# A change to a kernel

A Trainium2 kernel in raw Bass. Each change is traced through the code before it is run; then its result is given, and at the end why.

## The inputs

From the reference program:

~~~python
kernel_name = 'mk_macaron_d2_jaxref_r8_0cad33'
~~~

The reference program's inputs, by name, type and shape:

~~~text
L0_attn_x: float32 [4, 256, 512]
L0_attn_wq: float32 [512, 512]
L0_attn_wk: float32 [512, 128]
L0_attn_wv: float32 [512, 128]
L0_attn_wo: float32 [512, 512]
L0_ffn_gate_w: float32 [8, 512]
L0_ffn_base_w: float32 [512, 512]
L0_ffn_base_b: float32 [512]
L0_ffn_lora_A: float32 [8, 16, 512]
L0_ffn_lora_B: float32 [8, 512, 16]
L1_attn_in_proj_w: float32 [18560, 512]
L1_attn_conv_w: float32 [10240, 1, 4]
L1_attn_conv_b: float32 [10240]
L1_attn_dt_bias: float32 [128]
L1_attn_D: float32 [128]
L1_attn_norm_w: float32 [8192]
L1_attn_out_proj_w: float32 [512, 8192]
L1_ffn_W_gate: float32 [1376, 512]
L1_ffn_W_up: float32 [1376, 512]
L1_ffn_W_down: float32 [512, 1376]
~~~

## The kernel

This version passes the check below. Parts that the changes do not touch are left out, as marked.

~~~python
from contextlib import ExitStack
import numpy as np
import concourse.bass as bass
from concourse import mybir
ALU = mybir.AluOpType
ACT = mybir.ActivationFunctionType
F32 = mybir.dt.float32
F32R = mybir.dt.float32r
BF16 = mybir.dt.bfloat16
AX = mybir.AxisListType
P = 128
B, S, D = 4, 256, 512
KC = D // P
NT = B * S // P
# ... lines 15 to 18 left out
NH, NKV, HD = 32, 8, 16
NQKV = (NH + 2 * NKV) * HD
F = 1376
NF = -(-F // P)
MH, MP, NG, NST = 128, 64, 8, 128
# ... lines 24 to 26 left out
SLOTA, SLOTB = 6, 4
# ... lines 28 to 35 left out
def build(nc, x_in, w0_in, b0_in, lb_in, wqkv_in, wo_in, fa_in, fb_in, ma_in, mb_in, dtw_in, chp_in, cst_in, out):
    ctx = ExitStack()
    top = [-(-nc.sbuf_base // 64) * 64]
    def place(name, shape, dt, at=None):
        size = int(np.prod(shape[1:])) * (2 if dt == BF16 else 4)
        where = top[0] if at is None else at
        t = nc.alloc_sbuf_tensor_at(name, shape, dt, offset=where)
        if at is None:
            top[0] += -(-size // 32) * 32
# ... lines 45 to 56 stand in the diff
    slotA_at = top[0]
    wAh = place("wAh", [P, SLOTA, 512], F32R)
    wAl = place("wAl", [P, SLOTA, 512], F32R)
    slotB_at = top[0]
    wBh = place("wBh", [P, SLOTB, 512], F32R)
    wBl = place("wBl", [P, SLOTB, 512], F32R)
    rawA = place("rawA", [P, SLOTA, 512], F32, slotA_at + SLOTA * 512 * 4)
    rawB = place("rawB", [P, SLOTB, 512], F32, slotB_at + SLOTB * 512 * 4)
    region = top[0]
    wqh = place("wqh", [P, KC, NQKV], F32R, slotA_at)
    wql = place("wql", [P, KC, NQKV], F32R, slotA_at + KC * NQKV * 4)
    woh = place("woh", [P, KC, D], F32R, slotB_at)
    wol = place("wol", [P, KC, D], F32R, slotB_at + KC * D * 4)
    oT_at = top[0]
    worh = place("wo_raw", [P, KC, D], F32)
# ... lines 72 to 74 left out
    w0h = place("w0h", [P, KC, W0], F32R)
    w0l = place("w0l", [P, KC, W0], F32R)
# ... lines 77 to 88 left out
    vv = place("vv", [P, NT, NKV, 3 * HD], F32)
# ... lines 90 to 92 left out
    w0raw = place("w0raw", [P, KC, W0], F32, kT_at)
# ... lines 94 to 112 left out
    def head_bank(k, t):
        if k == 2 and t < 2:
            return 3 + t
        if k == 3 and t in (2, 3):
            return (4, 7)[t - 2]
        return 1
# ... lines 119 to 128 left out
    wqraw = place("wqraw", [P, KC, NQKV], F32, wq_at)
# ... lines 130 to 175 left out
    ps = ctx.enter_context(nc.psum_tensor("ps", [P, 8, 512], F32))
# ... lines 177 to 181 left out
    def sem(name):
        return ctx.enter_context(nc.semaphore(name))
    x_in_s = [sem(f"x_loaded{t}") for t in range(NT)]
    cst_in_s = sem("constants_loaded")
    chp_s = sem("params_loaded")
    w0_s = [sem(f"w0_loaded{kc}") for kc in range(KC)]
    lb_s, wq_s, wo_s, b0_s = (sem(n) for n in ("lb_loaded", "wqkv_loaded", "wo_loaded", "b0_loaded"))
    wres_hi, wres_lo = sem("resident_hi"), sem("resident_lo")
    w0_hi, w0_lo = sem("w0_hi"), sem("w0_lo")
    const_b = sem("bf16_constants")
    pads = sem("pads_cleared")
    x_new = sem("x_tile_updated")
    ln_var, ln_rstd, ln_norm, ln_tp, ln_hi, ln_lo = (
        sem(n) for n in ("ln_variance", "ln_rstd", "ln_normalized", "ln_transposed", "ln_hi", "ln_lo"))
    dve_step = sem("dve_step")
    act_step = sem("act_step")
    l0_bias, l0_mm, l0_max, l0_exp, l0_lw = (sem(n) for n in ("l0_bias", "l0_products", "l0_max", "l0_exp", "l0_lw"))
    l0_lwt, l0_lwhi, l0_lwlo, l0_lora = (sem(n) for n in ("l0_lw_transposed", "l0_lw_hi", "l0_lw_lo", "l0_lora"))
    a_proj, a_v, a_rope, a_qkt, a_qt, a_kt = (
        sem(n) for n in ("a_projected", "a_v_ready", "a_rope_ready", "a_qk_transposed", "a_qT_ready", "a_kT_ready"))
    a_qh, a_ql, a_kh, a_kl, a_pt2, a_tr2 = (
        sem(n) for n in ("a_q_hi", "a_q_lo", "a_k_hi", "a_k_lo", "a_probsT_second_ready", "a_second_transposed"))
    a_s, a_nm, a_exp, a_rc, a_p, a_tr, a_pt, a_pv, a_ohi, a_olo, a_o = (
        sem(n) for n in ("a_scores", "a_negmax", "a_exp", "a_recip", "a_probs", "a_probs_transposed", "a_probsT_ready",
                         "a_pv", "a_out_hi", "a_out_lo", "a_out_projected"))
    rawA_s = [sem(f"rawA_loaded{i}") for i in range(SLOTA)]
    rawB_s = [sem(f"rawB_loaded{i}") for i in range(SLOTB)]
    A_hi, A_lo, B_hi, B_lo = (sem(n) for n in ("wA_hi", "wA_lo", "wB_hi", "wB_lo"))
    f_gu, f_g, f_h, f_hh, f_hl = (
        sem(n) for n in ("f_gate_up", "f_silu", "f_hidden", "f_hidden_hi", "f_hidden_lo"))
    m_dtp, m_dts, m_dtd, m_dtt, m_dA, m_cst, m_csf, m_end, m_u, m_wdt, m_erow, m_ctt, m_ctok, m_scr = (
        sem(n) for n in ("m_dt_product", "m_dt_act", "m_dt_ready", "m_dt_transposed", "m_dA", "m_cumsum", "m_cs_ready",
                         "m_to_chunk_end", "m_chunk_end_decay", "m_end_weights", "m_start_decay", "m_cs_transposed",
                         "m_cs_tokens", "m_scratch_written"))
    m_dttok = sem("m_dt_tokens")
    m_in, m_acc, m_tap, m_conv, m_gate = (
        sem(n) for n in ("m_in_product", "m_conv_start", "m_conv_taps", "m_conv_silu", "m_gate_silu"))
    m_cb, m_cbm, m_exp, m_s, m_tr, m_xdt = (
        sem(n) for n in ("m_cb_product", "m_cb_masked", "m_exp", "m_s", "m_x_transposed", "m_xdt"))
    m_rows = [sem(f"m_rows_loaded{i}") for i in range(2)]
    m_y, m_yx, m_yg, m_yhi, m_ylo, m_sq, m_ss, m_out, m_osum = (
        sem(n) for n in ("m_y", "m_y_skip", "m_y_gated", "m_y_hi", "m_y_lo", "m_sq", "m_sumsq", "m_out_product",
                         "m_out_summed"))
# ... lines 225 to 230 stand in the diff
    m_rstd = sem("m_rstd")
    m_var = sem("m_mean_square")
    ln_shift = sem("ln_shift")
    m_par = sem("m_params")
    out_s = sem("out_stored")
    XB = [0, 0, 8, 16, 24, 24 + NT * NG]
    A0M = 2 * 2 * NF
# ... lines 238 to 240 left out
    B0G = 2 * NF
# ... lines 242 to 244 left out
    OB = 2 * NF
    DN = [0, OB + NT * NG * TPG // 2]
# ... lines 247 to 254 left out
    def ln_tile(k, t):
        return (k, t) if t < NT else (k + 1, t - NT)
    def ln_steps(i, k):
        steps = {1 + j: (k, AHEAD + j) for j in range(NT - AHEAD)}
        if i == 0:
            steps.update({NF + 2 + j: (k + 1, j) for j in range(AHEAD)})
# ... lines 261 to 296 left out
    def after_slot_fill(n, ring):
        return 16 * (n // ring + 1)
    @block.sync
    def _(sp):
# ... lines 301 to 309 stand in the diff
        sp.dma_start(chp[:, :], chp_in).then_inc(chp_s, 16)
        sp.dma_start(wqraw[:, :, :], wqkv_in).then_inc(wq_s, 16)
        sp.dma_start(worh[:, :, :], wo_in).then_inc(wo_s, 16)
        def load_A(n, src, g=0, per=0):
            slot, m = n % SLOTA, n - SLOTA
            if g == 0 and A0G <= m < A0G + 4:
                sp.wait_ge(m_in, chunk_count(0, 2 * (m - A0G) + 1))
            elif A0G <= m and n < A0F + SLOTA:
                sp.wait_ge(m_in, g * (2 * per) + 2 * (m - A0G) + 2)
            elif m == A0M:
                sp.wait_ge(m_dtp, 2)
            elif m >= 0:
                sp.wait_ge(f_gu, m + 1 if m < A0M else 4 * NF + m - A0F + 1)
            sp.dma_start(rawA[:, slot, :], src).then_inc(rawA_s[slot], 16)
        def load_B(n, src, g=0, per=0):
            slot, m = n % SLOTB, n - SLOTB
            if m >= B0F:
                sp.wait_ge(m_out, DN[1] + m - B0F + 1)
            elif m >= B0G or per:
                sp.wait_ge(m_out, g * (NT * per // 2) + OB + NT * ((m - B0G) // 2 + 1))
            elif m >= 0:
                sp.wait_ge(m_out, m + 1)
            sp.dma_start(rawB[:, slot, :], src).then_inc(rawB_s[slot], 16)
        def swiglu_loads(a0, b0, first):
            if first:
                sp.wait_ge(a_o, NT)
            else:
                for u in range(4):
                    load_A(a0 + u, fa_in[u // 2, u % 2])
            for h in range(2):
                for f in range(NF):
                    for u in range(2):
                        n = (h * NF + f) * 2 + u
                        if first or n >= 4:
                            load_A(a0 + n, fa_in[f, u])
                    load_B(b0 + h * NF + f, fb_in[f])
# ... lines 346 to 351 left out
        def mamba_rows(v, g):
            k = g * TPG + v
            if not (isinstance(k, int) and k < 2):
                sp.wait_ge(m_y, 2 * (k - 1) + FREE)
            h = slice(2 * k, 2 * k + 2) if isinstance(k, int) else bass.ds(2 * k, 2)
            sp.dma_start(eb[:, v % 2, :, :, :], scr[h].partition_broadcast(P)).then_inc(m_rows[v % 2], 16)
        def step(v, g, last=False):
# ... lines 359 to 370 left out
        def first_rows(p):
            rows, last = slice(4 * p, 4 * p + 4), slice(4 * p + 1, 4 * p + 4, 2)
            sp.wait_ge(m_csf, p + 1)
            sp.dma_start(scr[:, rows, :], csf[:, rows, :]).then_inc(m_scr, 16)
            sp.wait_ge(m_scr, 16 * (p + 1))
            sp.dma_start(eb[:, 0, :, rows, :], scr[0:2, rows, :].partition_broadcast(P)).then_inc(m_first[p], 16)
            for h in range(2):
                sp.dma_start(eb[:, 0, h, NT + 2 * p:NT + 2 * p + 2, :],
# ... lines 379 to 384 left out
        sp.dma_start(eb[:, 1, :, 0:NT, :], scr[2:4, 0:NT, :].partition_broadcast(P)).then_inc(m_rows[1], 16)
        for h in range(2):
            sp.dma_start(eb[:, 1, h, NT:NT + B, :],
# ... lines 388 to 390 left out
        sp.wait_ge(m_erow, 1)
        sp.dma_start(scr[:, NT:NT + B, :], erow[:, :, :]).then_inc(m_scr, 16)
        sp.wait_ge(m_scr, 48)
# ... lines 394 to 401 left out
        for t in range(NT):
            sp.wait_ge(x_new, XB[5] + NT + t + 1)
            sp.dma_start(ot[:, t, :], x[:, t, :]).then_inc(out_s, 16)
        sp.wait_ge(out_s, 16 * NT)
    @block.gpsimd
    def _(pool):
        nc.gpsimd.memset(vv[:, :, :, :], 0.0).then_inc(pads, 1)
        def layer_rstd(k, t):
            pool.wait_ge(ln_var, 8 * k + t + 1)
            s = t % 2
            nc.gpsimd.tensor_tensor(brs[:, s:s + 1], brs[:, s:s + 1], cst[:, C_POW:C_POW + 1],
                                    ALU.pow).then_inc(ln_rstd, 1)
# ... lines 414 to 417 left out
        for t in range(3):
            layer_rstd(0, t)
        pool.wait_ge(w0_lo, KC)
        split_lo(0, lbl[:, :], lb_raw[:, :], lbh[:, :])
        pool.wait_ge(b0_s, 16)
        nc.gpsimd.tensor_scalar(bh[:, :], bh[:, :], 0.5, None, ALU.mult).then_inc(const_b, 1)
# ... lines 424 to 430 stand in the diff
                    nc.gpsimd.tensor_tensor(x[:, t, :], x[:, t, :], bh[:, :], ALU.add).then_inc(l0_bias, 1)
                if i == 0 and 3 <= t < 7:
                    split_lo(1, wql[:, t - 3, :], wqraw[:, t - 3, :], wqh[:, t - 3, :])
                if i == 0 and 1 <= t < 3:
                    for tt in range(2):
                        nc.gpsimd.memset(kBD[0][:, t - 1, tt, :, :].bitcast(F32), 0.0).then_inc(pads, 1)
# ... lines 437 to 441 left out
        def key_lo(b, j):
            rows = slice(32 * j, 32 * j + 32)
# ... lines 444 to 449 left out
            else:
                pool.wait_ge(pads, PADS)
            nc.gpsimd.tensor_tensor(kk[rows, 1, :, j, :], kT[rows, :, b * S:(b + 1) * S],
                                    kk[rows, 0, :, j, :].bitcast(F32), ALU.subtract).then_inc(a_kl, 1)
        for t in range(NT):
            if t == NT - 1:
                pool.wait_ge(a_proj, NT)
                nc.gpsimd.memset(kBD[1][:, :, :, :, :].bitcast(F32), 0.0).then_inc(pads, 1)
            if AHEAD + 2 <= t + 3 < NT:
                layer_rstd(1, t + 3)
# ... lines 460 to 462 left out
            if t < 2:
                layer_rstd(1, AHEAD + t)
# ... lines 465 to 485 left out
        def lo_A(n, g=0, per=0):
            pool.wait_ge(A_hi, g * per + n + 1)
            slot = n % SLOTA
            nc.gpsimd.tensor_tensor(wAl[:, slot, :], rawA[:, slot, :], wAh[:, slot, :].bitcast(F32),
                                    ALU.subtract).then_inc(A_lo, 1)
# ... lines 491 to 495 left out
        for t in range(3):
            layer_rstd(2, t)
        bias(1, 2)
        def swiglu(i, k, a0, b0):
            steps = ln_steps(i, k)
            layer_rstd(k, AHEAD)
            layer_rstd(k, AHEAD + 1)
            for s in range(2 * NF):
                if s + 2 < 2 * NF or i == 0:
                    lo_A(a0 + 2 * (s + 2))
                    lo_A(a0 + 2 * (s + 2) + 1)
                if s + 1 < 2 * NF:
                    lo_B(b0 + s + 1)
                if s == NF and i == 0:
                    layer_rstd(k + 1, 0)
                    layer_rstd(k + 1, 1)
                if s in steps:
                    kn, t = steps[s]
                    if t % 4 < 2:
                        layer_rstd(kn, t + 2)
# ... lines 516 to 518 left out
        for t in range(AHEAD, NT):
            layer_rstd(4, t)
        lo_B(B0G)
        lo_B(B0G + 1)
        def square(v, g, p):
            pool.wait_ge(m_yg, 2 * (g * TPG + v) + p + 1 + FREE)
            half = slice(512 * p, 512 * p + 512)
# ... lines 526 to 539 left out
        def step(v, g, last=False, first=False):
# ... lines 541 to 552 left out
        def last_rstd(p):
            pool.wait_ge(m_var, NG + p + FREE)
            tiles = slice(4 * p, 4 * p + 4)
            nc.gpsimd.tensor_tensor(rstd[:, tiles], ss[:, tiles], cst[:, C_POW:C_POW + 4],
                                    ALU.pow).then_inc(m_rstd, 1)
        def finish():
            last_rstd(0)
            for t in range(AHEAD):
                layer_rstd(5, t)
# ... lines 562 to 579 left out
    def _(act):
        def layer_hi(k, t, bank):
            act.wait_ge(ln_tp, 8 * k + t + 1)
            nc.scalar.activation(xTh[:, :, t * P:(t + 1) * P], ps[:, bank, :].rearrange("p (k t) -> p k t", k=KC),
# ... lines 584 to 591 left out
        def w0_split(kc):
            act.wait_ge(w0_s[kc], 16)
            nc.scalar.activation(w0h[:, kc, :], w0raw[:, kc, :], ACT.Copy).then_inc(w0_hi, 1)
# ... lines 595 to 607 left out
        def hi_A(n, g=0, per=0):
            act.wait_ge(rawA_s[n % SLOTA], g * (16 * per // SLOTA) + after_slot_fill(n, SLOTA))
            nc.scalar.activation(wAh[:, n % SLOTA, :], rawA[:, n % SLOTA, :], ACT.Copy).then_inc(A_hi, 1)
# ... lines 611 to 613 left out
        def values(t):
            act.wait_ge(a_proj, t + 1)
            act.wait_ge(pads, 1)
            nc.scalar.activation(vv[:, t, :, HD:2 * HD],
# ... lines 618 to 625 left out
        def experts(i, k):
            def head_hi(t):
                layer_hi(*ln_tile(k, t), head_bank(*ln_tile(k, t)))
            def weighted_hi(m):
                n = 8 * i + m
                act.wait_ge(l0_lwt, n + 1)
                if n >= 2:
                    act.wait_ge(l0_lora, n - 1)
                nc.scalar.activation(lwTh[:, n % 2, :], ps[:, 0, 0:P], ACT.Copy).then_inc(l0_lwhi, 1)
            def gate_exp(t):
                act.wait_ge(l0_max, 8 * i + t + 1)
                nc.scalar.activation(e2[:, t % 2, :], v8[:, t % 2, 0:1], ACT.Exp, bias=v8[:, t % 2, 1:2],
                                     scale=-1.0).then_inc(l0_exp, 1)
            for t in range(NT):
                head_hi(t + 1)
                normalise(*ln_tile(k, t + 2))
# ... lines 642 to 647 stand in the diff
                    attention_constants()
                if i == 0 and t == 2:
                    act.wait_ge(wq_s, 16)
                    nc.scalar.activation(wqh[:, :, :], wqraw[:, :, :], ACT.Copy).then_inc(wres_hi, 1)
                if i == 0 and t == 4:
                    act.wait_ge(wo_s, 16)
                    nc.scalar.activation(woh[:, :, :], worh[:, :, :], ACT.Copy).then_inc(wres_hi, 1)
                if i == 1 and 1 <= t <= 4:
# ... lines 656 to 673 stand in the diff
            act.wait_ge(a_kt, 2 * b + 2)
            act.wait_ge(pads, PADS + min(b, 1))
            if b >= 2:
                act.wait_ge(a_s, UNITS * (b - 1))
            nc.scalar.activation(kBD[b % 2][rows, 0, :, j, :], kT[rows, :, b * S:(b + 1) * S],
                                 ACT.Copy).then_inc(a_kh, 1)
        def queries(t):
            act.wait_ge(a_qkt, t + 1)
            for m in range(2):
                nc.scalar.activation((xTh, xTl)[m][:, :, t * P:(t + 1) * P],
# ... lines 684 to 708 left out
        for n in range(N + LAG + 2):
# ... lines 710 to 720 left out
            elif n == N + 4:
                layer_hi(2, 0, head_bank(2, 0))
# ... lines 723 to 747 left out
        def swiglu(i, k, a0, b0):
            steps = ln_steps(i, k)
            for s in range(2 * NF):
                n = 2 * NF * i + s
                if s + 2 < 2 * NF or i == 0:
                    hi_A(a0 + 2 * (s + 2))
                    hi_A(a0 + 2 * (s + 2) + 1)
                if s + 1 < 2 * NF:
                    hi_B(b0 + s + 1)
                act.wait_ge(f_gu, 2 * n + 1)
# ... lines 758 to 763 left out
                if s >= 2:
                    act.wait_ge(m_out, DN[i] + s - 1)
# ... lines 766 to 777 left out
        def fetch_starts(to, g, n):
            heads = slice(2 * TPG * g, 2 * TPG * g + n) if isinstance(g, int) else bass.ds(g * (2 * TPG), n)
# ... lines 780 to 793 left out
        def conv_silu(g, c):
            tile, half = c // 2, slice(512 * (c % 2), 512 * (c % 2) + 512)
# ... lines 796 to 830 left out
        def y_hi(g, v, p):
            k = g * TPG + v
            act.wait_ge(m_yg, 2 * k + p + 1 + FREE)
            act.wait_ge(m_out, g * (NT * TPG // 2) + OB + NT * (v // 2) - 4 + 4 * p)
# ... lines 835 to 837 left out
        def step(v, g, last=False, first=False):
# ... lines 839 to 914 left out
        def dt_act(p, i):
            cols = slice(512 * p, 512 * p + 512)
            if i == 0:
                act.wait_ge(m_dtp, p + 1)
                nc.scalar.activation(dts[:, 0, cols], ps[:, (3, 6)[p], :], ACT.Identity,
# ... lines 920 to 922 left out
            if i == 1:
                nc.scalar.activation(dts[:, 1, cols], dts[:, 0, cols], ACT.Abs).then_inc(m_dts, 1)
            elif i == 2:
                nc.scalar.activation(dts[:, 2, cols], dts[:, 1, cols], ACT.Exp, scale=-1.0).then_inc(m_dts, 1)
            else:
                nc.scalar.activation(dts[:, 1, cols], dts[:, 2, cols], ACT.Ln, bias=1.0).then_inc(m_dts, 1)
# ... lines 929 to 1018 left out
    def _(dve):
# ... lines 1020 to 1024 left out
        def layer_stats(k, t):
            s = t % 2
            if k == 0:
                dve.wait_ge(x_in_s[t], 16)
            else:
                dve.wait_ge(x_new, XB[k] + t + 1)
            link(nc.vector.bn_stats(bst[:, s, :], x[:, t, :]))
            link(nc.vector.bn_aggr(bmv[:, s, :], bst[:, s, :]))
# ... lines 1033 to 1040 left out
        def shift(k, t):
            a, n = t % 2, 8 * k + t
            dve.wait_ge(ln_rstd, n + 1)
            if n >= 2:
                dve.wait_ge(ln_norm, n - 1)
            nc.vector.tensor_scalar(bsh[:, a:a + 1], bmv[:, a, 0:1], brs[:, a:a + 1], -1.0, ALU.mult,
                                    ALU.mult).then_inc(ln_shift, 1)
        def layer_lo(k, t, bank):
            dve.wait_ge(ln_hi, 8 * k + t + 1)
            cols = slice(t * P, (t + 1) * P)
            nc.vector.tensor_tensor(xTl[:, :, cols], ps[:, bank, :].rearrange("p (k t) -> p k t", k=KC),
                                    xTh[:, :, cols].bitcast(F32), ALU.subtract).then_inc(ln_lo, 1)
# ... lines 1053 to 1062 left out
        def statistics(k, t):
            if 8 * k + t >= 2:
                dve.wait_ge(ln_norm, 8 * k + t - 1)
            layer_stats(k, t)
        def add_attention(t):
            dve.wait_ge(a_o, t + 1)
            nc.vector.tensor_tensor(x[:, t, :], ps[:, 0, :], x[:, t, :], ALU.add).then_inc(x_new, 1)
        def experts(i, k):
            def w0_rest(kc):
                dve.wait_ge(w0_hi, kc + 1)
                nc.vector.tensor_tensor(w0l[:, kc, :], w0raw[:, kc, :], w0h[:, kc, :].bitcast(F32),
                                        ALU.subtract).then_inc(w0_lo, 1)
            if i == 0:
# ... lines 1076 to 1087 stand in the diff
                dve.wait_ge(l0_bias, 8 * i + m + 1)
                nc.vector.scalar_tensor_tensor(out=x[:, m, 0:HALF0], in0=ps[:, 2 + m % 3, 0:HALF0], scalar=0.5,
                                               in1=x[:, m, 0:HALF0], op0=ALU.mult, op1=ALU.add)
                nc.vector.scalar_tensor_tensor(out=x[:, m, HALF0:D], in0=ps[:, 5 + m % 3, 0:D - HALF0], scalar=0.5,
                                               in1=x[:, m, HALF0:D], op0=ALU.mult,
                                               op1=ALU.add).then_inc(x_new, 1)
            def weighted_lo(m):
                n = 8 * i + m
                dve.wait_ge(l0_lwhi, n + 1)
                nc.vector.tensor_tensor(lwTl[:, n % 2, :], ps[:, 0, 0:P], lwTh[:, n % 2, :].bitcast(F32),
                                        ALU.subtract).then_inc(l0_lwlo, 1)
            def head_lo(t):
                layer_lo(*ln_tile(k, t), head_bank(*ln_tile(k, t)))
            def gates(t):
                s, bank = t % 2, 5 + t % 3
                logits = ps[:, bank, W0 - E - HALF0:W0 - HALF0]
                dve.wait_ge(l0_mm, 8 * i + t + 1)
                nc.vector.max(v8[:, s, :], logits).then_inc(l0_max, 1)
                dve.wait_ge(l0_max, 8 * i + t + 1)
                link(nc.vector.max_index(i8[:, s, :], v8[:, s, :], logits))
                link(nc.vector.tensor_copy(i8f[:, s, :], i8[:, s, 0:2]))
                iota = cst[:, C_IOTA:C_IOTA + E]
                nc.vector.tensor_scalar(oh[:, s, 0, :], iota, i8f[:, s, 0:1], None, ALU.is_equal)
                dve.wait_ge(l0_exp, 8 * i + t + 1)
                nc.vector.tensor_scalar(dn[:, s, 0:1], e2[:, s, :], 1.0, 0.5, ALU.add, ALU.mult)
                link(nc.vector.tensor_scalar(oh[:, s, 1, :], iota, i8f[:, s, 1:2], e2[:, s, :],
                                             ALU.is_equal, ALU.mult))
                nc.vector.reciprocal(dn[:, s, 1:2], dn[:, s, 0:1])
                link(nc.vector.tensor_tensor(oh[:, s, 2, :], oh[:, s, 0, :], oh[:, s, 1, :], ALU.add))
                if 8 * i + t >= 2:
                    dve.wait_ge(l0_lwt, 8 * i + t - 1)
                nc.vector.scalar_tensor_tensor(
                    out=lw[:, s, :].rearrange("p (e r) -> p e r", e=E),
                    in0=ps[:, bank, D - HALF0:D - HALF0 + E * R].rearrange("p (e r) -> p e r", e=E),
                    scalar=dn[:, s, 1:2], in1=oh[:, s, 2, :].unsqueeze(2).to_broadcast([P, E, R]),
                    op0=ALU.mult, op1=ALU.mult).then_inc(l0_lw, 1)
            for t in range(NT - 1):
                if i == 1 and t == 1:
                    add_attention(NT - 1)
                shift(*ln_tile(k, t + 2))
                head_lo(t + 1)
                statistics(*ln_tile(k, t + 3))
                if t >= 2:
                    update(t - 2)
                if t >= 1:
                    weighted_lo(t - 1)
                gates(t)
            shift(k + 1, 1)
            head_lo(NT)
            statistics(k + 1, 2)
            if i == 0:
                update(NT - 3)
                weighted_lo(NT - 2)
                gates(NT - 1)
                shift(1, 2)
                head_lo(NT + 1)
                statistics(1, 3)
                update(NT - 2)
                weighted_lo(NT - 1)
# ... lines 1147 to 1162 stand in the diff
        def last_update():
            m = NT - 1
            dve.wait_ge(l0_lora, m + 1)
            dve.wait_ge(l0_bias, m + 1)
            nc.vector.scalar_tensor_tensor(out=x[:, m, 0:HALF0], in0=ps[:, 2 + m % 3, 0:HALF0], scalar=0.5,
                                           in1=x[:, m, 0:HALF0], op0=ALU.mult, op1=ALU.add)
            nc.vector.scalar_tensor_tensor(out=x[:, m, HALF0:D], in0=ps[:, 5 + m % 3, 0:D - HALF0], scalar=0.5,
                                           in1=x[:, m, HALF0:D], op0=ALU.mult, op1=ALU.add).then_inc(x_new, 1)
# ... lines 1171 to 1198 left out
        def attention():
# ... lines 1200 to 1230 left out
            for n in range(N + LAG + 4):
# ... lines 1232 to 1259 left out
                if n == N:
                    statistics(2, 0)
                elif n == N + 1:
                    statistics(2, 1)
                elif n == N + 2:
                    shift(2, 0)
                    shift(2, 1)
                elif n == N + 3:
                    statistics(2, 2)
                elif n == N + LAG + 3:
                    layer_lo(2, 0, head_bank(2, 0))
        attention()
        experts(1, 2)
        def swiglu(i, k):
# ... lines 1274 to 1279 left out
            for s in range(2 * NF):
                n = 2 * NF * i + s
# ... lines 1282 to 1285 left out
                dve.wait_ge(f_gu, 2 * n + 2)
# ... lines 1287 to 1299 left out
                    if t % 4 < 2:
                        layer_stats(kn, t + 2)
                if s == NF and i == 0:
                    layer_stats(k + 1, 0)
# ... lines 1304 to 1312 stand in the diff
            if tile < 2:
                at = CP_BC + tile * PBC + which
                per = 2 * PBC
            else:
# ... lines 1317 to 1340 left out
        def scale_x(v, g, p):
            k = g * TPG + v
            dve.wait_ge(m_tr, 2 * k + p + 1)
            h = slice(2 * k, 2 * k + 2) if isinstance(g, int) else bass.ds(2 * k, 2)
# ... lines 1345 to 1370 left out
        def skip(g, v, p):
            k = 2 * (g * TPG + v) + p
            half = slice(512 * p, 512 * p + 512)
# ... lines 1374 to 1377 left out
        def gate(g, v, p):
            k = 2 * (g * TPG + v) + p
            half = slice(512 * p, 512 * p + 512)
# ... lines 1381 to 1384 left out
        def y_lo(g, v, p):
            half = slice(512 * p, 512 * p + 512)
# ... lines 1387 to 1390 left out
        def update(g, t):
# ... lines 1392 to 1394 left out
            nc.vector.scalar_tensor_tensor(out=x[:, t, :], in0=oacc[:, t, :], scalar=rstd[:, t:t + 1],
                                           in1=x[:, t, :], op0=ALU.mult, op1=ALU.add).then_inc(x_new, 1)
        def evacuate(v, g, t):
            j = v // 2
            done = 8 * j + t + 1
            dve.wait_ge(m_out, g * (NT * TPG // 2) + OB + done)
            if j == 0:
                if g > 0:
                    dve.wait_ge(x_new, g * NT + XB[4] + t + 1)
# ... lines 1404 to 1416 left out
        def last_evacuate(t):
            done = 24 + t + 1
            dve.wait_ge(m_out, (NG - 1) * (NT * TPG // 2) + OB + done)
            dve.wait_ge(m_osum, 32 * (NG - 1) + done - 8 + FREE)
            nc.vector.tensor_tensor(oacc[:, t, :], ps[:, FBANK[t], :], oacc[:, t, :], ALU.add).then_inc(m_osum, 1)
        def finish():
# ... lines 1423 to 1430 left out
            for t in range(AHEAD):
                last_evacuate(t)
                update(g, t)
                if t >= 1:
                    shift(5, t - 1)
# ... lines 1436 to 1441 left out
            shift(5, 3)
# ... lines 1443 to 1455 left out
        def step(v, g, last=False, first=False):
# ... lines 1457 to 1520 left out
        def add_down(t):
            nc.vector.scalar_tensor_tensor(out=x[:, t, :], in0=ps[:, t, :], scalar=0.5, in1=x[:, t, :],
                                           op0=ALU.mult, op1=ALU.add).then_inc(x_new, 1)
        def dt_clip(p):
            cols = slice(512 * p, 512 * p + 512)
            dve.wait_ge(m_dts, 4 * p + 4)
            link(nc.vector.scalar_tensor_tensor(out=dts[:, 0, cols], in0=dts[:, 0, cols], scalar=0.0,
                                                in1=dts[:, 1, cols], op0=ALU.max, op1=ALU.add))
            nc.vector.tensor_scalar(dts[:, 0, cols], dts[:, 0, cols], 0.001, 100.0, ALU.max,
                                    ALU.min).then_inc(m_dtd, 1)
        def decay_rate(p):
            dve.wait_ge(m_dttok, p + 1)
            rows = slice(4 * p, 4 * p + 4)
# ... lines 1534 to 1542 left out
        dve.wait_ge(m_out, DN[0] + 2 * NF)
# ... lines 1544 to 1596 left out
    def _(pe):
        def mm(o, l, r, start, end, **kw):
            return nc.tensor.matmul(o, l, r, start=start, stop=end, **kw)
        def product(o, lh, ll, rh, rl, start=True, end=True, **kw):
            passes = [(a, b) for l, r in ((lh, rh), (lh, rl), (ll, rh)) for a, b in zip(l, r)]
            for n, (a, b) in enumerate(passes):
                last = mm(o, a, b, start and n == 0, end and n == len(passes) - 1, **kw)
            return last
        def layer_transpose(k, t, bank, single):
            pe.wait_ge(ln_norm, 8 * k + t + 1)
            need = 8 * k + t + (0 if single else -1)
            if need >= 1:
                pe.wait_ge(ln_lo, need)
            for kc in range(KC):
                last = nc.tensor.transpose(ps[:, bank, kc * P:(kc + 1) * P], work[:, t % 2, kc * P:(kc + 1) * P], ident)
            last.then_inc(ln_tp, 1)
# ... lines 1613 to 1618 stand in the diff
                pe.wait_ge(l0_lwlo, n + 1)
                if n == 0:
                    pe.wait_ge(wres_lo, 1)
                for q, (a, w) in enumerate(((lwTh, lbh), (lwTh, lbl), (lwTl, lbh))):
                    mm(ps[:, 2 + m % 3, 0:HALF0], a[:, n % 2, :], w[:, 0:HALF0], False, q == 2, skip_group_check=True)
                    last = mm(ps[:, 5 + m % 3, 0:D - HALF0], a[:, n % 2, :], w[:, HALF0:D], False, q == 2,
                              skip_group_check=True)
                last.then_inc(l0_lora, 1)
            def weighted(m):
# ... lines 1628 to 1631 left out
                if n == NT:
                    pe.wait_ge(x_new, XB[2] + NT)
                nc.tensor.transpose(ps[:, 0, 0:P], lw[:, n % 2, :], ident).then_inc(l0_lwt, 1)
            def head(t):
                kn, tn = ln_tile(k, t)
                bank = head_bank(kn, tn)
                if bank != 1:
                    pe.wait_ge(x_new, XB[3] + 6)
                layer_transpose(kn, tn, bank, bank == 1)
            def ready(t):
                pe.wait_ge(ln_lo, 8 * k + t + 1)
                pe.wait_ge(x_new, XB[k] + 8 * (k > 0) + t - 2)
            terms = ((0, 0), (0, 1), (1, 0))
            passes = [(a, w, kc) for a, w in terms for kc in range(KC)]
            def expert_product(t, a, w, kc, half, n):
                return mm(ps[:, (2, 5)[half] + t % 3, 0:HALF0], xT(t)[a][kc],
                          (w0h, w0l)[w][:, kc, half * HALF0:(half + 1) * HALF0], n == 0, n == len(passes) - 1)
            for t in range(-1 if i == 0 else 1, NT - i):
# ... lines 1650 to 1656 left out
                elif t < 3:
                    pe.wait_ge(ln_lo, 8 * k + t + 1)
                else:
                    ready(t)
                for n, (a, w, kc) in enumerate(passes):
                    if early and n < KC:
                        pe.wait_ge(w0_hi, kc + 1)
                    elif early and n < 2 * KC:
                        pe.wait_ge(w0_lo, kc + 1)
                    elif early and n == 2 * KC:
                        pe.wait_ge(ln_lo, 1)
# ... lines 1668 to 1675 left out
            if i == 0:
# ... lines 1677 to 1679 left out
                pe.wait_ge(x_new, XB[k] + 6)
# ... lines 1681 to 1685 left out
            else:
# ... lines 1687 to 1689 left out
                for half in (1, 0):
# ... lines 1691 to 1693 left out
                        if half and n == 9:
                            weighted(t - 1)
                        last = expert_product(t, a, w, kc, half, n)
                    if half:
# ... lines 1698 to 1703 stand in the diff
            if m == 0:
                pe.wait_ge(ln_lo, 8 + t + 1)
            xh, xl = xT(t)
            w = slice(384 * m, 384 * m + 384)
            last = product(ps[:, proj_bank(t, m), 0:384], xh, xl, [wqh[:, kc, w] for kc in range(KC)],
                           [wql[:, kc, w] for kc in range(KC)])
            if m == 1:
                last.then_inc(a_proj, 1)
        def project(t):
            project_half(t, 0)
            if t == 1:
                pe.wait_ge(x_new, NT)
            project_half(t, 1)
        def first_expert_tile(k):
            pe.wait_ge(ln_lo, 8 * k + 1)
            xh, xl = xT(0)
            for half in range(2):
                w = slice(half * HALF0, (half + 1) * HALF0)
# ... lines 1722 to 1727 stand in the diff
            pe.wait_ge(act_step, 5)
            def head_transposes(t):
                pe.wait_ge(a_rope, t + 1)
                pe.wait_ge(a_ql, t + 1)
# ... lines 1732 to 1740 left out
            def scores(n, h):
# ... lines 1742 to 1747 left out
                q = (xTh, xTl)[tt][:, r, t * P:(t + 1) * P]
                to = ps[:, score_bank(m), :]
                if qc == 0:
                    mm(to, identb[:, :], negb[:, :, :].rearrange("p j k -> p (j k)"), True, False)
                    mm(to, q, kBD[b % 2][:, 0, tt, :, 0:P], False, False)
                    last = mm(to, q, kBD[b % 2][:, 1, tt, :, 0:P], False, True)
                else:
                    hi, lo = (kBD[b % 2][:, z, tt, 2 * h:2 * h + 2, :].rearrange("p j k -> p (j k)") for z in range(2))
                    mm(to, q, hi, True, False)
                    mm(to, q, lo, False, True)
                    last = mm(to.rearrange("p (j k) -> p j k", j=2)[:, :, P:S], identb[:, :], negb[:, 0:2, :], False, True,
# ... lines 1759 to 1764 left out
            for t in range(NT):
                if AHEAD <= t + 1 < NT:
                    layer_transpose(1, t + 1, 0, True)
# ... lines 1768 to 1772 left out
                if t == 1:
                    layer_transpose(1, 3, 0, True)
# ... lines 1775 to 1778 left out
            for n in range(N + LAG + 3):
# ... lines 1780 to 1796 left out
                if n >= LAG + 1 and (n - LAG - 1) % 4 == 3 and n - LAG - 1 < N:
# ... lines 1798 to 1805 left out
                    for q, (kc, par) in enumerate(terms):
                        for j in range(4):
                            cols = slice(HD, 3 * HD) if par == 0 else slice(0, 2 * HD)
                            last = mm(ps[32 * j:32 * j + 32, 1, 0:256], vv[:, 2 * b + kc, 4 * tt + j, cols],
# ... lines 1810 to 1824 left out
                if n == N + 3:
                    pe.wait_ge(a_exp, UNITS * B)
                    layer_transpose(2, 0, head_bank(2, 0), True)
                elif n == N + 5:
                    layer_transpose(2, 1, head_bank(2, 1), False)
                    first_expert_tile(2)
                if proj_piece(n):
                    t, passes = proj_piece(n)
                    if passes[0] == 0:
                        pe.wait_ge(a_olo, 2 * t + 2)
                        if t >= 1:
                            pe.wait_ge(x_new, XB[2] + t)
                    for q in passes:
                        c = 4 * (t % 2) + q % 4
                        last = mm(ps[:, 0, :], (oTh, oTh, oTl)[q // 4][:, c, :], (woh, wol, woh)[q // 4][:, q % 4, :],
                                  q == 0, q == 11)
                    if passes[-1] == 11:
# ... lines 1842 to 1865 stand in the diff
                pe.wait_ge(m_osum, 32 * NG + FREE)
                pe.wait_ge(m_var, NG + 1 + FREE)
            for s in range(2 * NF + 1):
                n = 2 * NF * i + s
                if s < 2 * NF:
                    half = s // NF
                    if i == 0 and s == 0:
                        first_pair(k, a0)
                        continue
                    if i == 0 and s == 1:
                        pe.wait_ge(x_new, XB[k] + NT)
                    if s % NF == 0:
                        pe.wait_ge(ln_lo, 8 * k + 4 + 4 * half)
                    if s - 1 in steps:
                        kn, t = steps[s - 1]
                        pe.wait_ge(ln_lo, 8 * kn + t + 1)
                    if n >= 2:
                        pe.wait_ge(f_h, n - 1)
                    for u in range(2):
                        na = a0 + 2 * s + u
                        pe.wait_ge(A_lo, na + 1)
                        wh, wl = wA(na)
                        cols = slice(512 * half, 512 * half + 512)
                        last = product(ps[:, 2 * (n % 2) + u, :], wh, wl, [xTh[:, kc, cols] for kc in range(KC)],
                                       [xTl[:, kc, cols] for kc in range(KC)])
                        last.then_inc(f_gu, 1)
                if s in steps:
                    pe.wait_ge(f_g, n)
                    layer_transpose(*steps[s], 2 - 2 * (n % 2), True)
                if s == 2 * NF and i == 0:
                    chunk(0, 0)
                if s >= 1:
                    m = s - 1
                    nb = b0 + m
                    if m % NF == 0 and (m > 0):
                        pe.wait_ge(x_new, XB[k] + 8 + 4)
                    pe.wait_ge(f_hl, n)
                    pe.wait_ge(B_lo, nb + 1)
                    slot = (n - 1) % 2
                    for q in range(4):
                        cols = slice(q * P, (q + 1) * P)
# ... lines 1907 to 1913 stand in the diff
            pe.wait_ge(A_lo, g * NA_G + n + 1)
            if g == 0 and c < 8:
                bank = chunk_bank(g, c)
                if c == 0:
                    pe.wait_ge(f_h, 2 * NF - 1)
                elif c == 2:
                    pe.wait_ge(f_g, 2 * NF)
                elif c == 6:
                    pe.wait_ge(m_dts, 1)
                elif c % 2:
                    pe.wait_ge(ln_lo, 40)
# ... lines 1925 to 1935 left out
            wh, wl = wA(n)
            cols = slice(512 * half, 512 * half + 512)
            return product(ps[:, chunk_bank(g, c), :], wh, wl, [xTh[:, kc, cols] for kc in range(KC)],
                           [xTl[:, kc, cols] for kc in range(KC)])
        def chunk(g, c):
            in_chunk(g, c).then_inc(m_in, 1)
        def bc(g, b):
# ... lines 1943 to 1950 left out
            mm(ps[:, bank, 0:256], bT[:, o:o + P], cT[:, o:o + S], True, True)
            mm(ps[:, bank, 256:384], bT[:, o + P:o + S], cT[:, o + P:o + S], True, True).then_inc(m_cb, 1)
        def transposes(v, g, p):
# ... lines 1954 to 1957 left out
            for t in range(4):
                cols = slice((4 * p + t) * P, (4 * p + t + 1) * P)
                last = nc.tensor.transpose(ps[:, TBANK[p], t * P:(t + 1) * P], xc[:, v % 2, cols], ident)
            last.then_inc(m_tr, 1)
        def y_products(v, g, p):
# ... lines 1963 to 1966 left out
            halves = [(h, slice(MP * h, MP * h + MP)) for h in range(2)]
            for q in range(2):
                b = 2 * p + q
                first, second = slice(q * S, q * S + P), slice(q * S + P, q * S + S)
                for h, rows in halves:
                    mm(ps[rows, YBANK[p], first], xdt[:, 2 * b, rows], eb[:, v % 2, h, 2 * b, :], True, True,
                       tile_position=(0, MP * h))
                for h, rows in halves:
                    mm(ps[rows, YBANK[p], second], xdt[:, 2 * b + 1, rows], eb[:, v % 2, h, 2 * b + 1, :], True, False,
                       tile_position=(0, MP * h))
                for h, rows in halves:
                    last = mm(ps[rows, YBANK[p], second], xo[:, b, rows], eb[:, v % 2, h, NT + b, :], False, True,
                              tile_position=(0, MP * h))
            last.then_inc(m_y, 1)
        def out_products(v, g, half):
# ... lines 1982 to 1986 left out
            for t in range(4 * half, 4 * half + 4):
# ... lines 1988 to 1997 left out
                cols = slice(t * P, (t + 1) * P)
                last = product(ps[:, OBANK[t % 3], :], [yTh[:, q, cols] for q in range(2)],
                               [yTl[:, q, cols] for q in range(2)], [wBh[:, q, :] for q in nb],
                               [wBl[:, q, :] for q in nb])
                last.then_inc(m_out, 1)
        def sum_squares(g, bank):
            pe.wait_ge(m_sq, 2 * TPG * (g + 1) + FREE)
            pe.wait_ge(m_osum, 32 * g + 24 + 6 + FREE)
            for t in range(NT):
                last = mm(ps[:, bank, t:t + 1], sq[:, t * P:(t + 1) * P], ones, True, True)
            last.then_inc(m_ss, 1)
        def step(v, g, last=False, first=False):
# ... lines 2010 to 2038 left out
        def last_out(t, vs):
            cols = slice(t * P, (t + 1) * P)
            nb = [(B0G + v) % SLOTB for v in vs]
            return product(ps[:, FBANK[t], :], [yTh[:, v % 2, cols] for v in vs], [yTl[:, v % 2, cols] for v in vs],
                           [wBh[:, q, :] for q in nb], [wBl[:, q, :] for q in nb], vs[0] == TPG - 2, vs[-1] == TPG - 1)
        def last_squares(p):
# ... lines 2045 to 2050 left out
            for t in range(4 * p, 4 * p + 4):
                total = ps[:, SBANK[p], t - 4 * p:t - 4 * p + 1]
                mm(total, sq[:, t * P:(t + 1) * P], ones, True, False)
                last = mm(total, xdt[:, t, :], ones, False, True)
            last.then_inc(m_ss, 1)
        def finish():
# ... lines 2057 to 2073 left out
            for t in range(4):
                last_out(t, (v,)).then_inc(m_out, 1)
            pe.wait_ge(m_ylo, 2 * k + 2 + FREE)
            last_out(4, (v,)).then_inc(m_out, 1)
# ... lines 2078 to 2080 left out
            for t in range(5, NT):
                pe.wait_ge(m_osum, osum + t - 4)
                last_out(t, (v - 1, v)).then_inc(m_out, 1)
# ... lines 2084 to 2086 left out
        def dt_product(p):
            wh, wl = wA(A0M)
            cols = slice(512 * p, 512 * p + 512)
            product(ps[:, (3, 6)[p], :], wh, wl, [xTh[:, kc, cols] for kc in range(KC)],
                    [xTl[:, kc, cols] for kc in range(KC)]).then_inc(m_dtp, 1)
        def dt_transpose(p):
            pe.wait_ge(m_dtd, p + 1)
            for t in range(4):
                cols = slice((4 * p + t) * P, (4 * p + t + 1) * P)
# ... lines 2096 to 2118 left out
        pe.wait_ge(f_h, 2 * NF)
# ... lines 2120 to 2127 left out
        pe.wait_ge(x_new, XB[4] + NT)
        pe.wait_ge(ln_lo, 40)
# ... lines 2130 to 2235 left out
~~~

## The check

Each version is built for the chip and then run in the instruction-level simulator with its race detector on. The run must end, and the outputs must be finite and agree with the reference within bounds. A version can fail by a data race, a semaphore race, a deadlock, NaN or inf, wrong values, a read of memory that it has not written, or a refusal by the build. The simulator fills memory that was never written with NaN and refuses most reads of bytes that still belong to an earlier tile.

## Change 1, to the kernel above

~~~diff
--- before.py
+++ after.py
@@ -45,12 +45,12 @@
         assert where + size <= nc.sbuf_usable_end, name
         return t
     x = place("x", [P, NT, D], F32)
+    bst = place("bst", [P, 2, 6], F32)
     xTh = place("xTh", [P, KC, NT * P], F32R)
     xTl = place("xTl", [P, KC, NT * P], F32R)
     cst = place("cst", [P, C_END], F32)
     chp = place("chp", [P, CP_END], F32)
     work = place("work", [P, 2, D], F32)
-    bst = place("bst", [P, 2, 6], F32)
     bmv = place("bmv", [P, 2, 2], F32)
     brs = place("brs", [P, 2], F32)
     bsh = place("bsh", [P, 2], F32)
@@ -225,6 +225,7 @@
     m_sqt = sem("m_square")
     m_lsq = sem("m_last_square")
     m_second = sem("m_second_ends_loaded")
+    m_down = sem("last_down_product")
     m_ends = sem("m_end_sums")
     m_first = [sem(f"m_first_rows_loaded{i}") for i in range(2)]
     m_neg = sem("m_decay_exponent")
@@ -301,9 +302,11 @@
         xt = x_in.rearrange("b (c p) d -> p (b c) d", p=P)
         sp.dma_start(x[:, 0, :], xt[:, 0, :]).then_inc(x_in_s[0], 16)
         sp.dma_start(cst[:, :], cst_in).then_inc(cst_in_s, 16)
-        for kc in range(KC):
+        sp.dma_start(w0raw[:, 0, :], w0_in[:, 0, :]).then_inc(w0_s[0], 16)
+        sp.dma_start(x[:, 1, :], xt[:, 1, :]).then_inc(x_in_s[1], 16)
+        for kc in range(1, KC):
             sp.dma_start(w0raw[:, kc, :], w0_in[:, kc, :]).then_inc(w0_s[kc], 16)
-        for t in range(1, NT):
+        for t in range(2, NT):
             sp.dma_start(x[:, t, :], xt[:, t, :]).then_inc(x_in_s[t], 16)
         sp.dma_start(lb_raw[:, :], lb_in).then_inc(lb_s, 16)
         sp.dma_start(bh[:, :], b0_in.partition_broadcast(P)).then_inc(b0_s, 16)
@@ -424,7 +427,10 @@
         pool.wait_ge(const_b, 1)
         def bias(i, k):
             for t in range(NT + AHEAD - 3):
-                layer_rstd(*ln_tile(k, t + 3))
+                if i == 0 or t < NT:
+                    layer_rstd(*ln_tile(k, t + 3))
+                if i == 1 and t == NT - 1:
+                    layer_rstd(*ln_tile(k, t + 4))
                 if t < NT:
                     pool.wait_ge(ln_norm, 8 * k + t + 1)
                     pool.wait_ge(l0_lw, 8 * i + t + 1)
@@ -642,6 +648,7 @@
                 if t >= 1:
                     weighted_hi(t - 1)
                 if i == 1 and t == NT - 1:
+                    head_hi(NT + 1)
                     normalise(k + 1, 2)
                 gate_exp(t)
                 if i == 0 and t == 1:
@@ -656,18 +663,18 @@
                     hi_A(t - 1)
                 if i == 1 and t == 5:
                     hi_B(0)
-            head_hi(NT + 1)
             if i == 0:
+                head_hi(NT + 1)
                 normalise(1, 2)
                 weighted_hi(NT - 1)
                 values(0)
                 head_hi(NT + 2)
                 normalise(1, 3)
             else:
-                weighted_hi(NT - 1)
                 normalise(3, 3)
                 head_hi(NT + 2)
                 head_hi(NT + 3)
+                weighted_hi(NT - 1)
         experts(0, 0)
         def key_hi(b, j):
             rows = slice(32 * j, 32 * j + 32)
@@ -1076,12 +1083,12 @@
                 statistics(k, 0)
                 shift(0, 0)
                 w0_rest(0)
+                statistics(0, 1)
                 w0_rest(1)
                 layer_lo(0, 0, 1)
+                shift(0, 1)
                 w0_rest(2)
-                statistics(0, 1)
                 w0_rest(3)
-                shift(0, 1)
                 statistics(k, 2)
             def update(m):
                 dve.wait_ge(l0_lora, 8 * i + m + 1)
@@ -1147,16 +1154,16 @@
                 shift(1, 3)
             else:
                 weighted_lo(NT - 2)
-                shift(3, 2)
-                gates(NT - 1)
-                head_lo(NT + 1)
-                weighted_lo(NT - 1)
                 statistics(3, 3)
                 update(NT - 3)
+                shift(3, 2)
                 shift(3, 3)
+                head_lo(NT + 1)
+                gates(NT - 1)
+                weighted_lo(NT - 1)
                 head_lo(NT + 2)
+                head_lo(NT + 3)
                 update(NT - 2)
-                head_lo(NT + 3)
                 update(NT - 1)
         dve.wait_ge(cst_in_s, 16)
         experts(0, 0)
@@ -1304,9 +1311,12 @@
                     layer_norm(k + 1, 0)
                     layer_stats(k + 1, 1)
                 if s % NF == NF - 1 and (i, s) != (0, 2 * NF - 1):
-                    dve.wait_ge(m_out, DN[i] + s + 1)
+                    if s < 2 * NF - 1:
+                        dve.wait_ge(m_out, DN[i] + s + 1)
                     for q in range(4):
                         t = 4 * (s // NF) + q
+                        if s == 2 * NF - 1:
+                            dve.wait_ge(m_down, q + 1)
                         nc.vector.scalar_tensor_tensor(out=x[:, t, :], in0=ps[:, 4 + q, :], scalar=0.5, in1=x[:, t, :],
                                                        op0=ALU.mult, op1=ALU.add).then_inc(x_new, 1)
         def param(g, tile, which):
@@ -1613,6 +1623,17 @@
         def xT(t):
             cols = slice(t * P, (t + 1) * P)
             return [xTh[:, kc, cols] for kc in range(KC)], [xTl[:, kc, cols] for kc in range(KC)]
+        def wA(n):
+            s = n % SLOTA
+            v = [w[:, s, :].rearrange("p (k c) -> p k c", k=KC) for w in (wAh, wAl)]
+            return [v[0][:, kc, :] for kc in range(KC)], [v[1][:, kc, :] for kc in range(KC)]
+        def first_gate_up(k, part, u, a0):
+            cols = slice(256 * part, 256 * part + 256)
+            pe.wait_ge(ln_lo, 8 * k + 2 + 2 * part)
+            pe.wait_ge(A_lo, a0 + u + 1)
+            wh, wl = wA(a0 + u)
+            return product(ps[:, u, cols], wh, wl, [xTh[:, kc, cols] for kc in range(KC)],
+                           [xTl[:, kc, cols] for kc in range(KC)])
         def experts(i, k):
             def lora(m):
                 n = 8 * i + m
@@ -1698,6 +1719,10 @@
                         last.then_inc(l0_mm, 1)
                 head(NT + 1)
                 lora(t - 1)
+                first_gate_up(k + 1, 0, 1, 0)
+                for q in (2, 3):
+                    pe.wait_ge(x_new, XB[k + 1] + 6)
+                    layer_transpose(k + 1, q, head_bank(k + 1, q), False)
                 weighted(t)
                 lora(t)
         def project_half(t, m):
@@ -1722,6 +1747,10 @@
                 last = product(ps[:, (2, 5)[half], 0:HALF0], xh, xl, [w0h[:, kc, w] for kc in range(KC)],
                                [w0l[:, kc, w] for kc in range(KC)])
             last.then_inc(l0_mm, 1)
+        pe.wait_ge(pads, 1)
+        zeros = vv[:, 0, :, :].rearrange("p h d -> p (h d)")[:, 0:P]
+        for n in range(8):
+            mm(ps[:, 7, 0:P], zeros, zeros, True, True)
         pe.wait_ge(cst_in_s, 16)
         experts(0, 0)
         def attention():
@@ -1842,24 +1871,10 @@
                         last.then_inc(a_o, 1)
         attention()
         experts(1, 2)
-        def wA(n):
-            s = n % SLOTA
-            v = [w[:, s, :].rearrange("p (k c) -> p k c", k=KC) for w in (wAh, wAl)]
-            return [v[0][:, kc, :] for kc in range(KC)], [v[1][:, kc, :] for kc in range(KC)]
         def first_pair(k, a0):
-            for part in range(2):
-                pe.wait_ge(ln_lo, 8 * k + 2 + 2 * part)
-                cols = slice(256 * part, 256 * part + 256)
-                for u in range(2):
-                    pe.wait_ge(A_lo, a0 + u + 1)
-                    wh, wl = wA(a0 + u)
-                    last = product(ps[:, u, cols], wh, wl, [xTh[:, kc, cols] for kc in range(KC)],
-                                   [xTl[:, kc, cols] for kc in range(KC)])
-                    if part == 0:
-                        pe.wait_ge(x_new, XB[k] + 6)
-                        layer_transpose(k, 2 + u, head_bank(k, 2 + u), False)
-                    else:
-                        last.then_inc(f_gu, 1)
+            first_gate_up(k, 0, 0, a0)
+            for u in range(2):
+                first_gate_up(k, 1, u, a0).then_inc(f_gu, 1)
         def swiglu(i, k, a0, b0):
             steps = ln_steps(i, k)
             if i == 1:
@@ -1907,7 +1922,10 @@
                         last = product(ps[:, 4 + q, :], [hh[:, slot, cols]], [hl[:, slot, cols]],
                                        [wBh[:, nb % SLOTB, :]], [wBl[:, nb % SLOTB, :]],
                                        m % NF == 0, m % NF == NF - 1)
-                    last.then_inc(m_out, 1)
+                        if i == 1 and m == 2 * NF - 1:
+                            last.then_inc(m_down, 1)
+                    if i == 0 or m < 2 * NF - 1:
+                        last.then_inc(m_out, 1)
         def in_chunk(g, c):
             tile, half = c // 2, c % 2
             n = A0G + tile
~~~

### Trace

1. Hunks, in diff order.
- `bst` (2·6·4 = 48 B, rounded to 64) moves to just after `x`, so everything from `xTh` to `work` shifts by 64 B.
- New semaphore `m_down`.
- SP: the x tile 1 load goes between w0 chunks 0 and 1.
- Pool `bias`: rstd(3,3) moves before the bias add of tile 7.
- ACT `experts`: `head_hi(NT + 1)` moves into t=7 for i=1; `weighted_hi(7)` goes last.
- DVE: start of layer 0 reordered; tail of `experts(1)` reordered.
- DVE: the final half of the last SwiGLU waits on `m_down`.
- PE: `wA` moved; `first_gate_up` added; one quarter product and two transposes move into `experts(1)` (banks 1, 4, 7).
- PE: eight zero matmuls into bank 7.
- PE: the last down product increments `m_down` instead of `m_out`.

2. Placement. The total is unchanged, and 64 B keeps 32-byte alignment. Every printed alias uses a recorded address such as `slotA_at`, `slotB_at` or `kT_at`. The remaining placements are left out and cannot be judged.

3. Loads. Is any semaphore incremented twice? `w0_s[0]` gets one DMA and kc 1..3 get one each. `x_in_s` gets t=0, t=1 and then 2..7. Each has its own 16, so no wait can mix two transfers.

4. DVE start. `statistics(0, 1)` waits only on `x_in_s[1]`, since 8k+t=1 skips the ln_norm wait. `shift(0, 1)` waits ln_rstd 2, which Pool gives after ln_var 2. `layer_lo(0, 0, 1)` still waits ln_hi 1 and precedes `shift(0, 1)`, and ACT's `layer_hi(0,0)` faces no new predecessor on DVE. `w0_rest(1)` needs w0_hi 2 from ACT's `w0_split(1)`, which waits for its own load, `w0_s[1]`. No cycle appears.

5. Warm-up matmuls. Are the operands written? `zeros` is `vv[:, 0]` flattened to 8·48=384 and cut to 128 columns, inside what `nc.gpsimd.memset(vv[:, :, :, :], 0.0).then_inc(pads, 1)` clears. `pe.wait_ge(pads, 1)` covers that first increment, and the kBD clears come later on Pool. Operands are fp32 in SBUF with a 128×128 output in bank 7, which TensorE may write. The next printed user of bank 7 is tile 2 (5+2), on PE, where matmuls complete in order. ACT later writes vv after `a_proj`, incremented by a later matmul. Both directions are ordered.

6. Pool `bias(1, 2)`. `ln_steps` and the head sequence fit AHEAD=4, so the range is 9. At t=5, 6, 7 it computes rstd (3,0), (3,1), (3,2); at t=7 it also does `ln_tile(2, 11)` = (3,3). At t=8 nothing remains. The count reaches 28 in order, as before.

7. DVE tail, i=1. After the loop: shift(3,1), head_lo(8), statistics(3,2), weighted_lo(6), statistics(3,3), update(5), shift(3,2), shift(3,3), head_lo(9), gates(7), weighted_lo(7), head_lo(10), head_lo(11), update(6), update(7). statistics(3,3) waits ln_norm 26, from ACT's normalise(3,1) at t=7, and x_new 16+4=20. This also protects slot 1 of `brs`. shift(3,2) waits ln_rstd 27 and ln_norm 25; shift(3,3) waits 28 and 26. Pool reaches 28 without needing gates(7), because rstd(3,3) now precedes the l0_lw 16 wait. Left in the old place it would have closed a cycle; the Pool hunk prevents that.

8. ACT at t=7: head_hi(8), normalise(3,1), weighted_hi(6), head_hi(9), normalise(3,2), gate_exp(7). head_hi(9) waits ln_tp 26, from PE `head(NT + 1)`, which needs ln_norm 26 and ln_lo 25. Both precede it. gate_exp(7) waits l0_max 16 from gates(7), which DVE reaches after head_lo(9) on ln_hi 26. l0_mm 16 is given at the tile-7 half 1 product. Does normalise(3,2) need anything after gates(7)? Its shift is before gates(7), so no.

9. PE tail: head(9), lora(6), quarter product, transposes (3,2) and (3,3), weighted(7), lora(7). lora(6) needs l0_lwlo 15, which precedes statistics(3,3) on DVE. The quarter product waits ln_lo 24+2=26 and A_lo 2. ACT `hi_A(1)` runs at t=2; Pool's matching lo_A line is left out, but gates(7) does not depend on this product, so even a late Pool position in `bias` does not lock. The slots themselves follow `sp.wait_ge(a_o, NT)`.

10. Could bank 1 be overwritten while read? It held transpose (3,1). `layer_lo` reads it after ln_hi 26 and increments ln_lo to 26, and PE waits for exactly that. Operand columns 0:256 of xTh/xTl are tiles 0 and 1 of layer 3, complete at 26. Later transposes write tiles 2 and 3 only. Nothing printed touches bank 1 until `first_gate_up(k, 1, 1)`; its start clears bits across the bank, but the first quarter's sum is closed, and data survive a bit clear per the Trainium skill's PSUM page.

11. Transposes. `head_bank(3,2)`=4 and `head_bank(3,3)`=7, last held by tile 5 (2+2, 5+2). x_new 22 is update(5), before any of this on DVE. The expert sums still in use sit in tile 6's banks 2/5 and tile 7's 3/6, so no bit clear hits them. (3,2) waits ln_norm 27 and ln_lo 25. (3,3) waits ln_norm 28: ACT's normalise(3,3) follows gate_exp(7), already reachable. Then head_hi(10) and (11) find ln_tp 27, 28; PE goes to weighted(7) on l0_lw 16; ACT weighted_hi(7) on l0_lwt 16; DVE weighted_lo(7) on l0_lwhi 16; PE lora(7). None needs ln_lo 27. The new order closes.

12. Bank 0. The transpose of weighted(7) comes after lora(6)'s l0_lwlo 15, which covers the previous readers. `first_gate_up(k, 0, 0, a0)` follows lora(7), which waited for l0_lwlo 16, so bank 0 is free.

13. f_gu: part 1 u=0 gives 1 and u=1 gives 2. Load n=6 waits f_gu 1, after the last slot 0 read; n=7 waits 2, after both slot 1 reads. Second-half columns wait ln_lo 28, from head_lo(11). Four quarters are still computed.

14. `m_down`. At i=1, m=21 each q increments once and DVE waits 1, 2, 3, 4 on banks 4..7 separately. Does some wait want m_out DN[1]+22? `load_B` reaches at most DN[1]+18, ACT DN[1]+20, DVE at s=10 DN[1]+11; 21 are given. `DN[0] + 2 * NF` concerns i=0, still incremented. PE writes another bank while DVE reads, so no collision.

15. Weighing. Nothing traced fails. The riskiest new access is the early quarter product into bank 1, closed by `pe.wait_ge(ln_lo, 8 * k + 2 + 2 * part)`; the riskiest cycle is closed by moving rstd(3,3) ahead of the bias of tile 7. Residual doubt lies in left-out waits and aliases. The forecast is a pass.

Verdict before the run: it passes the check (chance of passing: 83 in 100).

### Result

The version passed the check. It also gave the right result on a Trainium2 chip.

## Why change 1 passed

A near version deadlocked:

~~~text
DeadlockException: Deadlock detected!
simulate(): machine quiescent with 18 timeline(s) still parked — deadlock:
  core 0 I-1362: parked on SemWait { wait: SyncWait { sync_type: semaphore, id: 137, ant_name: Some("l0_lw"), wait_mode: sem_ge_imm, wait_value: Some(16), wait_reg: None }, receive_overhead_ns: 35 }
  core 0 I-16113: parked on SemWait { wait: SyncWait { sync_type: semaphore, id: 130, ant_name: Some("ln_lo"), wait_mode: sem_ge_imm, wait_value: Some(26), wait_reg: None }, receive_overhead_ns: 12 }
[cut]
~~~

From that version to this one:

~~~diff
--- before.py
+++ after.py
@@ -428,5 +428,8 @@
         def bias(i, k):
             for t in range(NT + AHEAD - 3):
-                layer_rstd(*ln_tile(k, t + 3))
+                if i == 0 or t < NT:
+                    layer_rstd(*ln_tile(k, t + 3))
+                if i == 1 and t == NT - 1:
+                    layer_rstd(*ln_tile(k, t + 4))
                 if t < NT:
                     pool.wait_ge(ln_norm, 8 * k + t + 1)
~~~

The place most likely to break is the tail of `experts(1, 2)`. DVE now runs `shift(3, 3)`, which waits `ln_rstd` 28, before `gates(NT - 1)`, which gives `l0_lw` 16.

Pool gives the 28th `ln_rstd` in `layer_rstd(*ln_tile(k, t + 4))` at t = 7, before `pool.wait_ge(l0_lw, 8 * i + t + 1)`, which is 16 there. That rstd needs only `ln_var` 28 from `statistics(3,3)`, which DVE issues ahead of both shifts.

The near version issued rstd(3,3) at t = 8, after the wait for 16. Pool waited on `gates(7)`, DVE stood at `shift(3,3)` before it, and that shift waited on Pool. The message shows the wait on `l0_lw` 16 (I-1362, likely Pool). I-16113 on `ln_lo` 26 is likely PE in `first_gate_up(3, 0, 1, 0)`, since `head_lo(9)` stands behind the blocked shift. DVE's own wait is not in the printed part of the message.

In the kernel before the change, `gates(NT - 1)` preceded `shift(3, 3)`, so rstd at t = 8 was safe. The deciding rule comes from the code: each engine here stops at its next unmet wait, so the waits must form no cycle.

The trace in hindsight. The forecast was right. Step 7 decided it: `shift(3, 3)` needs `ln_rstd` 28 before `gates(7)` gives `l0_lw` 16, and the old Pool place would have closed a cycle. The near version's message agrees. Step 6's recount holds: nine trips, (3,0) to (3,2) at t = 5 to 7, (3,3) also at 7, nothing at 8. Steps 9 and 10 rightly put the quarter product behind `ln_lo` 26.

Steps 2, 4, 9 and 14 lean partly on left-out placements, ACT's start order, Pool's `lo_A` place and the unseen `B0F` and late waits. The simulator pass settles those for the check, and the chip run gave the right result.

To carry over. When a wait on one engine is moved ahead of the instruction that another engine waits for, check that the second engine issues the needed increment before its own wait, by walking both queues with the real semaphore counts through the last trips.
